# A change to a kernel

A Trainium2 kernel in Tile. Each change is traced through the code before it is run; then its result is given, and at the end why.

## The inputs

From the reference program:

~~~python
kernel_name = 'mk_cond_resid_d2_seqx_r4_e79b26'
~~~

The reference program's inputs, by name, type and shape:

~~~text
x: float32 [2, 1024, 256]
cond_1024: float32 [2, 256]
L0_cond_W_in: float32 [256, 256]
L0_cond_b_in: float32 [256]
L0_cond_Wih0: float32 [768, 256]
L0_cond_Whh0: float32 [768, 256]
L0_cond_bih0: float32 [768]
L0_cond_bhh0: float32 [768]
L0_cond_Wih1: float32 [768, 256]
L0_cond_Whh1: float32 [768, 256]
L0_cond_bih1: float32 [768]
L0_cond_bhh1: float32 [768]
L0_cond_W_out: float32 [256, 256]
L0_cond_b_out: float32 [256]
L0_cond_W_gate: float32 [256, 256]
L0_cond_b_gate: float32 [256]
L1_cond_router_W: float32 [512, 8]
L1_cond_router_bias: float32 [8]
L1_cond_w1: float32 [256, 512]
L1_cond_w3: float32 [256, 512]
L1_cond_w2: float32 [512, 256]
L1_cond_W1e: float32 [8, 256, 256]
L1_cond_W2e: float32 [8, 256, 256]
~~~

## The kernel

This version passes the check below.

~~~python
from contextlib import ExitStack
import concourse.bass as bass
import concourse.tile as tile
from concourse import mybir
from concourse.masks import make_identity
from concourse._compat import with_exitstack
FP = mybir.dt.float32
BF = mybir.dt.bfloat16
I32 = mybir.dt.int32
AF = mybir.ActivationFunctionType
ALU = mybir.AluOpType
AX = mybir.AxisListType
PSUM = bass.MemoryType.PSUM
P = 128
B = 2
T = 1024
D = 256
KD = D // P
N = B * T
HS = 512
KS = HS // P
E = 8
Q = 4
U = D // Q
R = P // Q
J = R // B
L = T // J
AHEAD = (64, 40)
TOL = 2.0**-19
TB = 512
NT = N // P
BIG = 3.0e38
B_IN, B_OUT, B_GATE, COND, RBIAS = 0, 2, 4, 6, 10
PACKED = 18
@with_exitstack
def gru_moe(ctx, tc, xT, vec, bias, w_in, wih0, whh0, wih1, whh1, w_out, w_gate, router, w1, w3, w2, w1e, w2e, out):
    nc = tc.nc
    const = ctx.enter_context(tc.tile_pool(name="const", bufs=1))
    def weights(src, k, m, name, queue):
        t = const.tile([P, k, m], FP, name=name)
        queue.dma_start(out=t, in_=src.rearrange("(k p) m -> p k m", p=P))
        return t
    vec_sb = const.tile([P, PACKED], FP, name="vec_sb")
    nc.sync.dma_start(out=vec_sb, in_=vec)
    w_in_sb = weights(w_in, KD, D, "w_in_sb", nc.sync)
    x_sb = const.tile([P, KD, N], FP, name="x_sb")
    xT_v = xT.rearrange("(k p) n -> p k n", p=P)
    for n0 in range(0, N, TB):
        for k in range(KD):
            nc.sync.dma_start(out=x_sb[:, k, n0 : n0 + TB], in_=xT_v[:, k, n0 : n0 + TB])
    gru = ExitStack()
    gru_only = gru.enter_context(tc.tile_pool(name="gru_only", bufs=1))
    with tc.tile_pool(name="setup", bufs=1) as setup:
        both = []
        for layer in range(2):
            t = setup.tile([P, 2, Q, 3, U], FP, name=f"both{layer}")
            nc.scalar.dma_start(
                out=t.rearrange("p i q g u -> p (i q g u)"), in_=bias[layer : layer + 1, :].to_broadcast([P, 2 * 3 * D])
            )
            both.append(t)
        wih0_sb = weights(wih0, KD, 3 * D, "wih0_sb", nc.scalar)
        whh0_sb = weights(whh0, KD, 3 * D, "whh0_sb", nc.scalar)
        wih1_sb = weights(wih1, KD, 3 * D, "wih1_sb", nc.scalar)
        whh1_sb = weights(whh1, KD, 3 * D, "whh1_sb", nc.scalar)
        w_gate_sb = weights(w_gate, KD, D, "w_gate_sb", nc.gpsimd)
        w_out_sb = weights(w_out, KD, D, "w_out_sb", nc.gpsimd)
        router_sb = weights(router, 2 * KD, E, "router_sb", nc.gpsimd)
        w1_sb = weights(w1, KD, HS, "w1_sb", nc.gpsimd)
        w3_sb = weights(w3, KD, HS, "w3_sb", nc.gpsimd)
        w2_sb = weights(w2, KS, D, "w2_sb", nc.gpsimd)
        w1e_sb = weights(w1e, E * KD, D, "w1e_sb", nc.gpsimd)
        w2e_sb = weights(w2e, E * KD, D, "w2e_sb", nc.gpsimd)
        ident = const.tile([P, P], FP, name="ident")
        make_identity(nc, ident)
        ones = const.tile([P, 1], FP, name="ones")
        nc.vector.memset(ones, 1.0)
        mix_bias = const.tile([P, KD, B], FP, name="mix_bias")
        for k in range(KD):
            nc.vector.tensor_scalar(
                mix_bias[:, k, :],
                vec_sb[:, COND + k * B : COND + (k + 1) * B],
                vec_sb[:, B_IN + k : B_IN + k + 1],
                None,
                ALU.add,
            )
        picks = gru_only.tile([P, R], BF, name="picks")
        nc.vector.memset(picks, 0.0)
        for i in range(3):
            nc.vector.memset(picks[32 * i : 32 * i + 1, :], 1.0)
        parts = []
        for layer in range(2):
            bt = setup.tile([P, Q, 4, U], FP, name=f"bt{layer}")
            nc.vector.tensor_copy(bt[:, :, 0, :], both[layer][:, 1, :, 2, :])
            nc.vector.tensor_tensor(bt[:, :, 1:3, :], both[layer][:, 0, :, 0:2, :], both[layer][:, 1, :, 0:2, :], ALU.add)
            nc.vector.tensor_copy(bt[:, :, 3, :], both[layer][:, 0, :, 2, :])
            part = gru_only.tile([P, Q, 4, U], BF, name=f"part{layer}")
            nc.gpsimd.memset(part, 0.0)
            for i in range(3):
                rounded = setup.tile([P, Q, 4, U], BF, name=f"rounded{layer}")
                nc.vector.tensor_copy(rounded, bt)
                at = slice(32 * i, 32 * i + 1)
                nc.vector.tensor_copy(part[at], rounded[at])
                if i < 2:
                    nc.vector.tensor_tensor(bt, bt, rounded, ALU.subtract)
            parts.append(part)
    wih_sb, whh_sb = (wih0_sb, wih1_sb), (whh0_sb, whh1_sb)
    mixed = gru_only.tile([P, KD, N], FP, name="mixed")
    hs = [pool.tile([P, KD, N], FP, name=f"h{layer}") for layer, pool in enumerate((gru_only, const))]
    gate = const.tile([P, KD, B], FP, name="gate")
    zero_state = gru_only.tile([P, KD, R], FP, name="zero_state")
    nc.vector.memset(zero_state, 0.0)
    zero_row = gru_only.tile([P, U], FP, name="zero_row")
    nc.vector.memset(zero_row, 0.0)
    def cols(i):
        return slice(R * i, R * (i + 1))
    with tc.tile_pool(name="step", bufs=3) as step_pool, tc.tile_pool(name="edge", bufs=1) as edge, tc.tile_pool(
        name="p_step", bufs=2, space=PSUM
    ) as p_step, tc.tile_pool(name="p_mix", bufs=2, space=PSUM) as p_mix:
        def mix(n0):
            for m in range(KD):
                ps = p_mix.tile([P, TB], FP, name="ps_mix")
                for k in range(KD):
                    nc.tensor.matmul(
                        out=ps,
                        lhsT=w_in_sb[:, k, m * P : (m + 1) * P],
                        rhs=x_sb[:, k, n0 : n0 + TB],
                        start=(k == 0),
                        stop=(k == KD - 1),
                    )
                of = ps.rearrange("p (s b j) -> p s b j", b=B, j=J)
                to = mixed[:, m, n0 : n0 + TB].rearrange("p (s b j) -> p s b j", b=B, j=J)
                for b in range(B):
                    nc.scalar.activation(to[:, :, b, :], of[:, :, b, :], AF.Tanh, bias=mix_bias[:, m, b : b + 1])
        sums = [None, None]
        rows = [None, None]
        def begin(layer, given):
            ps = sums[layer] = p_step.tile([P, 4 * U], FP, name=f"ps_step{layer}")
            for q in range(Q):
                nc.tensor.matmul(
                    out=ps[32 * q : 32 * (q + 1), :],
                    lhsT=picks,
                    rhs=parts[layer][:, q, :, :].rearrange("p g u -> p (g u)"),
                    start=True,
                    stop=False,
                    tile_position=(0, 32 * q),
                )
            for k in range(KD):
                for q in range(Q):
                    nc.tensor.matmul(
                        out=ps[32 * q : 32 * (q + 1), U : 4 * U],
                        lhsT=given(k),
                        rhs=wih_sb[layer][:, k, q * 3 * U : (q + 1) * 3 * U],
                        start=False,
                        stop=False,
                        tile_position=(0, 32 * q),
                    )
        def begin_at(layer, i):
            begin(layer, lambda k: (mixed, hs[0])[layer][:, k, cols(i)])
        def add_state(layer, state):
            ps = sums[layer]
            for k in range(KD):
                for q in range(Q):
                    nc.tensor.matmul(
                        out=ps[32 * q : 32 * (q + 1), 0 : 3 * U],
                        lhsT=state[:, k, :],
                        rhs=whh_sb[layer][:, k, q * 3 * U : (q + 1) * 3 * U],
                        start=False,
                        stop=(k == KD - 1),
                        tile_position=(0, 32 * q),
                    )
            return ps
        def finish(layer, ps, to):
            h = rows[layer]
            def new(name):
                return step_pool.tile([P, U], FP, name=f"{name}{layer}")
            r, z, a, s, n, zh, zn, row = (new(name) for name in ("r", "z", "a", "s", "n", "zh", "zn", "row"))
            nc.scalar.activation(r, ps[:, U : 2 * U], AF.Sigmoid)
            nc.scalar.activation(z, ps[:, 2 * U : 3 * U], AF.Sigmoid)
            nc.vector.tensor_tensor(a, ps[:, 0:U], r, ALU.mult)
            nc.vector.tensor_tensor(s, a, ps[:, 3 * U : 4 * U], ALU.add)
            nc.scalar.activation(n, s, AF.Tanh)
            nc.vector.tensor_tensor(zh, z, h, ALU.mult)
            nc.vector.scalar_tensor_tensor(zn, z, 1.0, n, ALU.subtract, ALU.mult)
            nc.vector.tensor_tensor(row, zh, zn, ALU.subtract)
            nc.vector.transpose(to, row)
            rows[layer] = row
        def shifted(layer, name):
            t = edge.tile([P, KD, R], FP, name=f"{name}{layer}")
            nc.gpsimd.memset(t, 0.0)
            end = hs[layer][:, :, cols(L - 1)]
            for b in range(B):
                nc.vector.tensor_copy(t[:, :, b * J + 1 : (b + 1) * J], end[:, :, b * J : (b + 1) * J - 1])
            return t
        def turned(state, name):
            t = edge.tile([P, U], FP, name=name)
            nc.vector.transpose(t, state.rearrange("p k r -> p (k r)"))
            return t
        starts, start_rows = [None, None], [None, None]
        def restart(layer):
            starts[layer] = shifted(layer, "start")
            start_rows[layer] = rows[layer] = turned(starts[layer], f"start_row{layer}")
        fits = []
        def compare(layer):
            end = shifted(layer, "end")
            off = edge.tile([P, KD, R], FP, name=f"off{layer}")
            nc.vector.tensor_tensor(off, end, starts[layer], ALU.subtract)
            off = turned(off, f"off_row{layer}")
            most = edge.tile([P, 2], FP, name=f"most{layer}")
            nc.vector.tensor_reduce(most[:, 0:1], off, AX.X, ALU.max, apply_absolute_value=True)
            nc.vector.tensor_reduce(most[:, 1:2], start_rows[layer], AX.X, ALU.max, apply_absolute_value=True)
            fit = edge.tile([P, 1], FP, name=f"fit{layer}")
            nc.vector.scalar_tensor_tensor(fit, most[:, 1:2], TOL, most[:, 0:1], ALU.mult, ALU.is_ge)
            fits.append(fit)
        mix(0)
        first = L - AHEAD[0]
        begin_at(0, first)
        state, rows[0] = zero_state, zero_row
        for i in range(first, L):
            ps = add_state(0, state)
            if (i + 1) % (TB // R) == TB // R // 2 and i + 1 < L - TB // R:
                mix((i // (TB // R) + 1) * TB)
            begin_at(0, (i + 1) % L)
            finish(0, ps, hs[0][:, :, cols(i)])
            state = hs[0][:, :, cols(i)]
        restart(0)
        state = starts[0]
        first = L - AHEAD[1]
        for i in range(L + 1):
            if i < L:
                ps = add_state(0, state)
            if i > first:
                begin_at(1, i - 1)
                ps1 = add_state(1, zero_state if i == first + 1 else hs[1][:, :, cols(i - 2)])
                if i == first + 1:
                    rows[1] = zero_row
            if i + 1 < L:
                begin_at(0, i + 1)
            if i < L:
                finish(0, ps, hs[0][:, :, cols(i)])
                state = hs[0][:, :, cols(i)]
            if i > first:
                finish(1, ps1, hs[1][:, :, cols(i - 1)])
        begin_at(1, 0)
        restart(1)
        compare(0)
        state = starts[1]
        for i in range(L):
            ps = add_state(1, state)
            if i + 1 < L:
                begin_at(1, i + 1)
            finish(1, ps, hs[1][:, :, cols(i)])
            state = hs[1][:, :, cols(i)]
        compare(1)
        ps = p_mix.tile([P, KD, B], FP, name="ps_gate", tag="ps_mix")
        for m in range(KD):
            for k in range(KD):
                nc.tensor.matmul(
                    out=ps[:, m, :],
                    lhsT=w_gate_sb[:, k, m * P : (m + 1) * P],
                    rhs=vec_sb[:, COND + k * B : COND + (k + 1) * B],
                    start=(k == 0),
                    stop=(k == KD - 1),
                )
        for m in range(KD):
            nc.scalar.activation(gate[:, m, :], ps[:, m, :], AF.Sigmoid, bias=vec_sb[:, B_GATE + m : B_GATE + m + 1])
        nc.vector.tensor_scalar(gate, gate, 1.0, None, ALU.add)
        fit = edge.tile([P, 1], FP, name="fit")
        nc.vector.tensor_tensor(fit, fits[0], fits[1], ALU.mult)
        ps = p_mix.tile([P, 1], FP, name="ps_fit", tag="ps_mix")
        nc.tensor.matmul(out=ps[0:1, :], lhsT=fit, rhs=ones, start=True, stop=True)
        count = edge.tile([P, 1], I32, name="count")
        nc.vector.tensor_copy(count[0:1, :], ps[0:1, :])
        n_fit = nc.values_load(count[0:1, 0:1], min_val=0, max_val=P)
        with tc.If(n_fit < P):
            turn_rows = [edge.tile([P, U], FP, name=f"turn_row{layer}") for layer in range(2)]
            turn_states = [edge.tile([P, KD, R], FP, name=f"turn_state{layer}") for layer in range(2)]
            column = edge.tile([P, KD, R], FP, name="column")
            for t in (*turn_rows, *turn_states, column):
                nc.vector.memset(t, 0.0)
            with tc.For_i(0, T, 1) as t:
                chunk = t >> (L.bit_length() - 1)
                chunk.max_val = J - 1
                at = (t & (L - 1)) * R + chunk
                for b in range(B):
                    for k in range(KD):
                        nc.vector.tensor_copy(column[:, k, b : b + 1], mixed[:, k, bass.ds(at + b * J, 1)])
                for layer in range(2):
                    begin(layer, lambda k: (column, turn_states[0])[layer][:, k, :])
                    ps = add_state(layer, turn_states[layer])
                    rows[layer] = turn_rows[layer]
                    finish(layer, ps, turn_states[layer])
                    nc.vector.tensor_copy(turn_rows[layer], rows[layer])
                for b in range(B):
                    for k in range(KD):
                        nc.vector.tensor_copy(hs[1][:, k, bass.ds(at + b * J, 1)], turn_states[1][:, k, b : b + 1])
    gru.close()
    post = ctx.enter_context(tc.tile_pool(name="post", bufs=1))
    x1 = post.tile([P, KD, N], FP, name="x1")
    hid = post.tile([P, KS, N], FP, name="hid")
    comb = post.tile([P, NT, E], FP, name="comb")
    cond_b = post.tile([P, KD, P // R, B, J], FP, name="cond_b")
    for k in range(KD):
        for b in range(B):
            at = COND + k * B + b
            nc.vector.tensor_copy(
                cond_b[:, k, :, b, :], vec_sb[:, at : at + 1].unsqueeze(2).to_broadcast([P, P // R, J])
            )
    with tc.tile_pool(name="wk", bufs=2) as wk, tc.tile_pool(name="route", bufs=1) as route, tc.tile_pool(
        name="p_x1", bufs=2, space=PSUM
    ) as p_x1, tc.tile_pool(name="p_ab", bufs=2, space=PSUM) as p_ab, tc.tile_pool(
        name="p_log", bufs=1, space=PSUM
    ) as p_log:
        logits = p_log.tile([P, NT, E], FP, name="logits")
        for blk in range(N // TB):
            n0 = blk * TB
            gated = wk.tile([P, KD, TB], FP, name="gated")
            for k in range(KD):
                nc.vector.tensor_tensor(
                    gated[:, k, :].rearrange("p (s b j) -> p s b j", b=B, j=J),
                    hs[1][:, k, n0 : n0 + TB].rearrange("p (s b j) -> p s b j", b=B, j=J),
                    gate[:, k, :].unsqueeze(1).unsqueeze(3).to_broadcast([P, TB // R, B, J]),
                    ALU.mult,
                )
            for m in range(KD):
                ps = p_x1.tile([P, TB], FP, name="ps_x1")
                for k in range(KD):
                    nc.tensor.matmul(
                        out=ps,
                        lhsT=w_out_sb[:, k, m * P : (m + 1) * P],
                        rhs=gated[:, k, :],
                        start=(k == 0),
                        stop=(k == KD - 1),
                    )
                nc.vector.scalar_tensor_tensor(
                    x1[:, m, n0 : n0 + TB],
                    ps,
                    vec_sb[:, B_OUT + m : B_OUT + m + 1],
                    x_sb[:, m, n0 : n0 + TB],
                    ALU.add,
                    ALU.add,
                )
            for j in range(n0 // P, (n0 + TB) // P):
                for k in range(2 * KD):
                    lhsT = (
                        x1[:, k, j * P : (j + 1) * P]
                        if k < KD
                        else cond_b[:, k - KD, :, :, :].rearrange("p s b j -> p (s b j)")
                    )
                    nc.tensor.matmul(
                        out=logits[:, j, :], lhsT=lhsT, rhs=router_sb[:, k, :], start=(k == 0), stop=(k == 2 * KD - 1)
                    )
            for m in range(KS):
                pa = p_ab.tile([P, TB], FP, name="pa")
                pb = p_ab.tile([P, TB], FP, name="pb")
                for w, ps in ((w1_sb, pa), (w3_sb, pb)):
                    for k in range(KD):
                        nc.tensor.matmul(
                            out=ps,
                            lhsT=w[:, k, m * P : (m + 1) * P],
                            rhs=x1[:, k, n0 : n0 + TB],
                            start=(k == 0),
                            stop=(k == KD - 1),
                        )
                sig = wk.tile([P, TB], FP, name="sig")
                nc.scalar.activation(sig, pa, AF.Sigmoid)
                silu = wk.tile([P, TB], FP, name="silu")
                nc.vector.tensor_tensor(silu, pa, sig, ALU.mult)
                nc.vector.tensor_tensor(hid[:, m, n0 : n0 + TB], silu, pb, ALU.mult)
        def rt(name, e=E):
            return route.tile([P, NT, e], FP, name=name)
        def wide(t):
            return t.to_broadcast([P, NT, E])
        iota = rt("iota")
        for e in range(E):
            nc.gpsimd.memset(iota[:, :, e : e + 1], float(e))
        s = rt("s")
        nc.scalar.activation(s, logits, AF.Sigmoid)
        sel = rt("sel")
        nc.vector.tensor_tensor(
            sel, s, vec_sb[:, RBIAS : RBIAS + E].unsqueeze(1).to_broadcast([P, NT, E]), ALU.add
        )
        chosen = []
        for i in range(2):
            top = rt(f"top{i}", 1)
            nc.vector.tensor_reduce(top, sel, AX.X, ALU.max)
            at = rt(f"at{i}")
            nc.vector.tensor_tensor(at, sel, wide(top), ALU.is_equal)
            place = rt(f"place{i}")
            nc.vector.scalar_tensor_tensor(place, iota, float(E), at, ALU.subtract, ALU.mult)
            first = rt(f"first{i}", 1)
            nc.vector.tensor_reduce(first, place, AX.X, ALU.min)
            nc.vector.tensor_scalar(first, first, float(E), None, ALU.add)
            one = rt(f"one{i}")
            nc.vector.tensor_tensor(one, iota, wide(first), ALU.is_equal)
            chosen.append(one)
            if i == 0:
                rest = rt("rest")
                nc.vector.scalar_tensor_tensor(rest, one, -BIG, sel, ALU.mult, ALU.add)
                sel = rest
        both = rt("both")
        nc.vector.tensor_tensor(both, chosen[0], chosen[1], ALU.add)
        s_sel = rt("s_sel")
        nc.vector.tensor_tensor(s_sel, s, both, ALU.mult)
        denom = rt("denom", 1)
        nc.vector.tensor_reduce(denom, s_sel, AX.X, ALU.add)
        large = rt("large", 1)
        nc.vector.tensor_scalar(large, denom, 1e-9, None, ALU.is_gt)
        rec = rt("rec", 1)
        nc.vector.tensor_scalar(rec, denom, 1e-9, None, ALU.add)
        nc.vector.reciprocal(rec, rec)
        nc.vector.tensor_tensor(rec, rec, large, ALU.mult)
        half = rt("half", 1)
        nc.vector.tensor_scalar(half, large, -0.5, 0.5, ALU.mult, ALU.add)
        share = rt("share")
        nc.vector.tensor_tensor(share, s_sel, wide(rec), ALU.mult)
        alike = rt("alike")
        nc.vector.tensor_tensor(alike, both, wide(half), ALU.mult)
        nc.vector.tensor_tensor(comb, share, alike, ALU.add)
    JB = TB // P
    with tc.tile_pool(name="he", bufs=2) as hep, tc.tile_pool(name="acc", bufs=2) as accp, tc.tile_pool(
        name="p_h", bufs=3, space=PSUM
    ) as p_h, tc.tile_pool(name="p_y", bufs=3, space=PSUM) as p_y, tc.tile_pool(
        name="p_t", bufs=2, space=PSUM
    ) as p_t:
        for blk in range(N // TB):
            n0 = blk * TB
            acc = accp.tile([P, JB, D], FP, name="acc")
            for j in range(JB):
                ps = p_y.tile([P, D], FP, name="ps_s", tag="ps_y")
                for k in range(KS):
                    nc.tensor.matmul(
                        out=ps,
                        lhsT=hid[:, k, n0 + j * P : n0 + (j + 1) * P],
                        rhs=w2_sb[:, k, :],
                        start=(k == 0),
                        stop=(k == KS - 1),
                    )
                nc.vector.tensor_copy(acc[:, j, :], ps)
            for e in range(E):
                he = hep.tile([P, KD, TB], FP, name="he")
                for m in range(KD):
                    ps = p_h.tile([P, TB], FP, name="ps_h")
                    for k in range(KD):
                        nc.tensor.matmul(
                            out=ps,
                            lhsT=w1e_sb[:, e * KD + k, m * P : (m + 1) * P],
                            rhs=x1[:, k, n0 : n0 + TB],
                            start=(k == 0),
                            stop=(k == KD - 1),
                        )
                    nc.scalar.activation(he[:, m, :], ps, AF.Gelu)
                for j in range(JB):
                    ps = p_y.tile([P, D], FP, name="ps_y")
                    for k in range(KD):
                        nc.tensor.matmul(
                            out=ps,
                            lhsT=he[:, k, j * P : (j + 1) * P],
                            rhs=w2e_sb[:, e * KD + k, :],
                            start=(k == 0),
                            stop=(k == KD - 1),
                        )
                    nc.vector.scalar_tensor_tensor(
                        acc[:, j, :], ps, comb[:, blk * JB + j, e : e + 1], acc[:, j, :], ALU.mult, ALU.add
                    )
            o = accp.tile([P, JB, D], FP, name="o")
            for j in range(JB):
                ps = p_t.tile([P, D], FP, name="ps_t")
                for k in range(KD):
                    nc.tensor.transpose(
                        ps[:, k * P : (k + 1) * P], x1[:, k, n0 + j * P : n0 + (j + 1) * P], ident
                    )
                nc.vector.scalar_tensor_tensor(o[:, j, :], acc[:, j, :], 1.0 / 3.0, ps, ALU.mult, ALU.add)
            nc.sync.dma_start(out=out[n0 : n0 + TB, :].rearrange("(j p) d -> p j d", p=P), in_=o)
def kernel(**inputs):
    import numpy as np
    import concourse.bacc as bacc
    from concourse.bass_utils import run_bass_kernel_spmd
    a = {name: np.asarray(v) for name, v in inputs.items()}
    def cols(v):
        return v.reshape(-1, P).T
    def quarters(v, order=(0, 1, 2)):
        return v.reshape(-1, 3, Q, U)[:, list(order)].swapaxes(1, 2).reshape(-1, 3 * D)
    def states(v):
        return v.reshape(Q, KD, R, -1).swapaxes(0, 1).reshape(D, -1)
    vec = np.concatenate(
        [cols(a["L0_cond_b_in"]), cols(a["L0_cond_b_out"]), cols(states(a["L0_cond_b_gate"]))]
        + [a["cond_1024"].reshape(B, KD, P).transpose(2, 1, 0).reshape(P, KD * B)]
        + [np.broadcast_to(a["L1_cond_router_bias"], (P, E))],
        axis=1,
    )
    def wih(i):
        return quarters(a[f"L0_cond_Wih{i}"].T)
    def whh(i):
        return states(quarters(a[f"L0_cond_Whh{i}"].T, (2, 0, 1)))
    bias = np.stack(
        [np.concatenate([quarters(a[f"L0_cond_b{n}{i}"]) for n in ("ih", "hh")], axis=1)[0] for i in range(2)]
    )
    given = {
        "xT": a["x"].reshape(B, J, L, D).transpose(3, 2, 0, 1).reshape(D, N),
        "vec": vec,
        "bias": bias,
        "w_in": a["L0_cond_W_in"].T,
        "wih0": wih(0),
        "whh0": whh(0),
        "wih1": states(wih(1)),
        "whh1": whh(1),
        "w_out": states(a["L0_cond_W_out"].T),
        "w_gate": states(a["L0_cond_W_gate"]).T,
        "router": a["L1_cond_router_W"],
        "w1": a["L1_cond_w1"],
        "w3": a["L1_cond_w3"],
        "w2": a["L1_cond_w2"],
        "w1e": a["L1_cond_W1e"].reshape(E * D, D),
        "w2e": a["L1_cond_W2e"].reshape(E * D, D),
    }
    nc = bacc.Bacc("TRN2", target_bir_lowering=False, num_devices=1)
    arrays, args = {}, []
    for name, v in given.items():
        v = np.ascontiguousarray(v)
        arrays[f"in_{name}"] = v
        args.append(nc.dram_tensor(f"in_{name}", v.shape, mybir.dt.from_np(v.dtype), kind="ExternalInput").ap())
    args.append(nc.dram_tensor("out_dram", (N, D), FP, kind="ExternalOutput").ap())
    with tile.TileContext(nc) as tc:
        gru_moe(tc, *args)
    r = run_bass_kernel_spmd(nc, [arrays], core_ids=[0])
    return r.results[0]["out_dram"].reshape(L, B, J, D).transpose(1, 2, 0, 3).reshape(B, T, D)
~~~

## The check

Each version is built for the chip and then run in the instruction-level simulator with its race detector on. The run must end, and the outputs must be finite and agree with the reference within bounds. A version can fail by a data race, a semaphore race, a deadlock, NaN or inf, wrong values, a read of memory that it has not written, or a refusal by the build. The simulator fills memory that was never written with NaN and refuses most reads of bytes that still belong to an earlier tile. Tile gives a tile its slot at its first write; tiles of one tag take their slots in the order in which the code first writes them, while other ready work may be reordered; a deadlock over slots is found when the kernel is built. The race detector takes semaphore waits and drains, with what follows from them, as order. Queue order serves between TensorE's matmuls and transposes, except in the row-tile case below; on another engine it does not order a compute instruction's write after an earlier compute instruction's read, whatever the distance. It also counts as data races, when nothing orders them, two engines on one PSUM bank and 32-partition quadrant, reads included; two matmuls from different row tiles of one tiling mode into one bank and quadrant; and two Pool instructions in which different Q7 cores both read or both write the same 16 partitions, the cores being counted from each operand's start partition. A wait on an engine's compute instruction covers its earlier compute instructions. Most reads of SBUF or PSUM bytes last written under another tensor's name are refused, padding included.

## Change 1, to the kernel above

~~~diff
--- before.py
+++ after.py
@@ -24,9 +24,11 @@
 U = D // Q
 R = P // Q
 J = R // B
-L = T // J
+G = 2
+S = T // J
+L = S // G
 AHEAD = (64, 40)
-TOL = 2.0**-19
+TOL = 2.0**-18
 TB = 512
 NT = N // P
 BIG = 3.0e38
@@ -114,7 +116,7 @@
     def cols(i):
         return slice(R * i, R * (i + 1))
     with tc.tile_pool(name="step", bufs=3) as step_pool, tc.tile_pool(name="edge", bufs=1) as edge, tc.tile_pool(
-        name="p_step", bufs=2, space=PSUM
+        name="p_step", bufs=1, space=PSUM
     ) as p_step, tc.tile_pool(name="p_mix", bufs=2, space=PSUM) as p_mix:
         def mix(n0):
             for m in range(KD):
@@ -131,10 +133,11 @@
                 to = mixed[:, m, n0 : n0 + TB].rearrange("p (s b j) -> p s b j", b=B, j=J)
                 for b in range(B):
                     nc.scalar.activation(to[:, :, b, :], of[:, :, b, :], AF.Tanh, bias=mix_bias[:, m, b : b + 1])
-        sums = [None, None]
-        rows = [None, None]
-        def begin(layer, given):
-            ps = sums[layer] = p_step.tile([P, 4 * U], FP, name=f"ps_step{layer}")
+        chains = [(layer, g) for layer in range(2) for g in range(G)]
+        sums, rows, states, starts, start_rows = ({} for _ in range(5))
+        def begin(chain, given):
+            layer = chain[0]
+            ps = sums[chain] = p_step.tile([P, 4 * U], FP, name="ps_step%d%d" % chain)
             for q in range(Q):
                 nc.tensor.matmul(
                     out=ps[32 * q : 32 * (q + 1), :],
@@ -154,25 +157,22 @@
                         stop=False,
                         tile_position=(0, 32 * q),
                     )
-        def begin_at(layer, i):
-            begin(layer, lambda k: (mixed, hs[0])[layer][:, k, cols(i)])
-        def add_state(layer, state):
-            ps = sums[layer]
+        def add_state(chain):
+            ps, layer = sums[chain], chain[0]
             for k in range(KD):
                 for q in range(Q):
                     nc.tensor.matmul(
                         out=ps[32 * q : 32 * (q + 1), 0 : 3 * U],
-                        lhsT=state[:, k, :],
+                        lhsT=states[chain][:, k, :],
                         rhs=whh_sb[layer][:, k, q * 3 * U : (q + 1) * 3 * U],
                         start=False,
                         stop=(k == KD - 1),
                         tile_position=(0, 32 * q),
                     )
-            return ps
-        def finish(layer, ps, to):
-            h = rows[layer]
+        def finish(chain, to):
+            ps, h = sums[chain], rows[chain]
             def new(name):
-                return step_pool.tile([P, U], FP, name=f"{name}{layer}")
+                return step_pool.tile([P, U], FP, name=name + "%d%d" % chain)
             r, z, a, s, n, zh, zn, row = (new(name) for name in ("r", "z", "a", "s", "n", "zh", "zn", "row"))
             nc.scalar.activation(r, ps[:, U : 2 * U], AF.Sigmoid)
             nc.scalar.activation(z, ps[:, 2 * U : 3 * U], AF.Sigmoid)
@@ -183,11 +183,15 @@
             nc.vector.scalar_tensor_tensor(zn, z, 1.0, n, ALU.subtract, ALU.mult)
             nc.vector.tensor_tensor(row, zh, zn, ALU.subtract)
             nc.vector.transpose(to, row)
-            rows[layer] = row
-        def shifted(layer, name):
-            t = edge.tile([P, KD, R], FP, name=f"{name}{layer}")
+            rows[chain], states[chain] = row, to
+        def given(chain, name):
+            layer, g = chain
+            t = edge.tile([P, KD, R], FP, name=name + "%d%d" % chain)
+            end = hs[layer][:, :, cols(((g - 1) % G + 1) * L - 1)]
+            if g:
+                nc.vector.tensor_copy(t, end)
+                return t
             nc.gpsimd.memset(t, 0.0)
-            end = hs[layer][:, :, cols(L - 1)]
             for b in range(B):
                 nc.vector.tensor_copy(t[:, :, b * J + 1 : (b + 1) * J], end[:, :, b * J : (b + 1) * J - 1])
             return t
@@ -195,62 +199,53 @@
             t = edge.tile([P, U], FP, name=name)
             nc.vector.transpose(t, state.rearrange("p k r -> p (k r)"))
             return t
-        starts, start_rows = [None, None], [None, None]
-        def restart(layer):
-            starts[layer] = shifted(layer, "start")
-            start_rows[layer] = rows[layer] = turned(starts[layer], f"start_row{layer}")
+        def fit(chain):
+            off = edge.tile([P, KD, R], FP, name="off%d%d" % chain)
+            nc.vector.tensor_tensor(off, given(chain, "end"), starts[chain], ALU.subtract)
+            off = turned(off, "off_row%d%d" % chain)
+            most = edge.tile([P, 2], FP, name="most%d%d" % chain)
+            nc.vector.tensor_reduce(most[:, 0:1], off, AX.X, ALU.max, apply_absolute_value=True)
+            nc.vector.tensor_reduce(most[:, 1:2], start_rows[chain], AX.X, ALU.max, apply_absolute_value=True)
+            t = edge.tile([P, 1], FP, name="fit%d%d" % chain)
+            nc.vector.scalar_tensor_tensor(t, most[:, 1:2], TOL, most[:, 0:1], ALU.mult, ALU.is_ge)
+            return t
+        def position(chain, tick):
+            return tick - AHEAD[0] - (L + 1) * chain[0]
+        def runs(chain, tick):
+            return -AHEAD[chain[0]] <= position(chain, tick) < L
+        def at(chain, tick):
+            return cols(chain[1] * L + position(chain, tick) % L)
+        def begin_at(chain, tick):
+            begin(chain, lambda k: (mixed, hs[0])[chain[0]][:, k, at(chain, tick)])
         fits = []
-        def compare(layer):
-            end = shifted(layer, "end")
-            off = edge.tile([P, KD, R], FP, name=f"off{layer}")
-            nc.vector.tensor_tensor(off, end, starts[layer], ALU.subtract)
-            off = turned(off, f"off_row{layer}")
-            most = edge.tile([P, 2], FP, name=f"most{layer}")
-            nc.vector.tensor_reduce(most[:, 0:1], off, AX.X, ALU.max, apply_absolute_value=True)
-            nc.vector.tensor_reduce(most[:, 1:2], start_rows[layer], AX.X, ALU.max, apply_absolute_value=True)
-            fit = edge.tile([P, 1], FP, name=f"fit{layer}")
-            nc.vector.scalar_tensor_tensor(fit, most[:, 1:2], TOL, most[:, 0:1], ALU.mult, ALU.is_ge)
-            fits.append(fit)
-        mix(0)
-        first = L - AHEAD[0]
-        begin_at(0, first)
-        state, rows[0] = zero_state, zero_row
-        for i in range(first, L):
-            ps = add_state(0, state)
-            if (i + 1) % (TB // R) == TB // R // 2 and i + 1 < L - TB // R:
-                mix((i // (TB // R) + 1) * TB)
-            begin_at(0, (i + 1) % L)
-            finish(0, ps, hs[0][:, :, cols(i)])
-            state = hs[0][:, :, cols(i)]
-        restart(0)
-        state = starts[0]
-        first = L - AHEAD[1]
-        for i in range(L + 1):
-            if i < L:
-                ps = add_state(0, state)
-            if i > first:
-                begin_at(1, i - 1)
-                ps1 = add_state(1, zero_state if i == first + 1 else hs[1][:, :, cols(i - 2)])
-                if i == first + 1:
-                    rows[1] = zero_row
-            if i + 1 < L:
-                begin_at(0, i + 1)
-            if i < L:
-                finish(0, ps, hs[0][:, :, cols(i)])
-                state = hs[0][:, :, cols(i)]
-            if i > first:
-                finish(1, ps1, hs[1][:, :, cols(i - 1)])
-        begin_at(1, 0)
-        restart(1)
-        compare(0)
-        state = starts[1]
-        for i in range(L):
-            ps = add_state(1, state)
-            if i + 1 < L:
-                begin_at(1, i + 1)
-            finish(1, ps, hs[1][:, :, cols(i)])
-            state = hs[1][:, :, cols(i)]
-        compare(1)
+        blocks = [g * L * R + i * TB for i in range(L * R // TB) for g in range(G)]
+        for n0 in blocks[:G]:
+            mix(n0)
+        blocks = blocks[G:]
+        last = None
+        for tick in range(AHEAD[0] + 2 * L + 1):
+            for chain in chains:
+                if runs(chain, tick) and position(chain, tick) % L == 0:
+                    starts[chain] = states[chain] = given(chain, "start")
+                    start_rows[chain] = rows[chain] = turned(starts[chain], "start_row%d%d" % chain)
+            now = [chain for chain in chains if runs(chain, tick)]
+            for chain in now:
+                if chain not in states:
+                    states[chain], rows[chain] = zero_state, zero_row
+                if chain not in sums:
+                    begin_at(chain, tick)
+                add_state(chain)
+                if last is not None and (runs(last[0], last[1])):
+                    begin_at(*last)
+                last = (chain, tick + 1)
+                finish(chain, hs[chain[0]][:, :, at(chain, tick)])
+            if blocks and tick % (TB // R) == TB // R // 4:
+                for n0 in blocks[:G]:
+                    mix(n0)
+                blocks = blocks[G:]
+            for layer in range(2):
+                if position((layer, 0), tick) == L - 1:
+                    fits += [fit((layer, g)) for g in range(G)]
         ps = p_mix.tile([P, KD, B], FP, name="ps_gate", tag="ps_mix")
         for m in range(KD):
             for k in range(KD):
@@ -264,10 +259,10 @@
         for m in range(KD):
             nc.scalar.activation(gate[:, m, :], ps[:, m, :], AF.Sigmoid, bias=vec_sb[:, B_GATE + m : B_GATE + m + 1])
         nc.vector.tensor_scalar(gate, gate, 1.0, None, ALU.add)
-        fit = edge.tile([P, 1], FP, name="fit")
-        nc.vector.tensor_tensor(fit, fits[0], fits[1], ALU.mult)
+        for t in fits[1:]:
+            nc.vector.tensor_tensor(fits[0], fits[0], t, ALU.mult)
         ps = p_mix.tile([P, 1], FP, name="ps_fit", tag="ps_mix")
-        nc.tensor.matmul(out=ps[0:1, :], lhsT=fit, rhs=ones, start=True, stop=True)
+        nc.tensor.matmul(out=ps[0:1, :], lhsT=fits[0], rhs=ones, start=True, stop=True)
         count = edge.tile([P, 1], I32, name="count")
         nc.vector.tensor_copy(count[0:1, :], ps[0:1, :])
         n_fit = nc.values_load(count[0:1, 0:1], min_val=0, max_val=P)
@@ -278,21 +273,22 @@
             for t in (*turn_rows, *turn_states, column):
                 nc.vector.memset(t, 0.0)
             with tc.For_i(0, T, 1) as t:
-                chunk = t >> (L.bit_length() - 1)
+                chunk = t >> (S.bit_length() - 1)
                 chunk.max_val = J - 1
-                at = (t & (L - 1)) * R + chunk
+                n = (t & (S - 1)) * R + chunk
                 for b in range(B):
                     for k in range(KD):
-                        nc.vector.tensor_copy(column[:, k, b : b + 1], mixed[:, k, bass.ds(at + b * J, 1)])
+                        nc.vector.tensor_copy(column[:, k, b : b + 1], mixed[:, k, bass.ds(n + b * J, 1)])
                 for layer in range(2):
-                    begin(layer, lambda k: (column, turn_states[0])[layer][:, k, :])
-                    ps = add_state(layer, turn_states[layer])
-                    rows[layer] = turn_rows[layer]
-                    finish(layer, ps, turn_states[layer])
-                    nc.vector.tensor_copy(turn_rows[layer], rows[layer])
+                    chain = (layer, 0)
+                    rows[chain], states[chain] = turn_rows[layer], turn_states[layer]
+                    begin(chain, lambda k: (column, turn_states[0])[layer][:, k, :])
+                    add_state(chain)
+                    finish(chain, turn_states[layer])
+                    nc.vector.tensor_copy(turn_rows[layer], rows[chain])
                 for b in range(B):
                     for k in range(KD):
-                        nc.vector.tensor_copy(hs[1][:, k, bass.ds(at + b * J, 1)], turn_states[1][:, k, b : b + 1])
+                        nc.vector.tensor_copy(hs[1][:, k, bass.ds(n + b * J, 1)], turn_states[1][:, k, b : b + 1])
     gru.close()
     post = ctx.enter_context(tc.tile_pool(name="post", bufs=1))
     x1 = post.tile([P, KD, N], FP, name="x1")
@@ -496,7 +492,7 @@
         [np.concatenate([quarters(a[f"L0_cond_b{n}{i}"]) for n in ("ih", "hh")], axis=1)[0] for i in range(2)]
     )
     given = {
-        "xT": a["x"].reshape(B, J, L, D).transpose(3, 2, 0, 1).reshape(D, N),
+        "xT": a["x"].reshape(B, J, S, D).transpose(3, 2, 0, 1).reshape(D, N),
         "vec": vec,
         "bias": bias,
         "w_in": a["L0_cond_W_in"].T,
@@ -523,4 +519,4 @@
     with tile.TileContext(nc) as tc:
         gru_moe(tc, *args)
     r = run_bass_kernel_spmd(nc, [arrays], core_ids=[0])
-    return r.results[0]["out_dram"].reshape(L, B, J, D).transpose(1, 2, 0, 3).reshape(B, T, D)
+    return r.results[0]["out_dram"].reshape(S, B, J, D).transpose(1, 2, 0, 3).reshape(B, T, D)
~~~

### Trace

1. The diff, hunk by hunk.
 - Constants: `G = 2`, `S = T // J`, `L = S // G`, and `TOL` doubled. With R = 32, B = 2 and J = 16 this gives S = 64 and L = 32.
 - Pools: `p_step` goes from `bufs=2` to `bufs=1`.
 - `chains` and `begin`: four chains `(layer, g)`, four PSUM tags `ps_step00` to `ps_step11`, and dicts for `sums`, `rows`, `states`, `starts`, `start_rows`.
 - `add_state` and `finish`: keyed by chain; `finish` sets `rows[chain], states[chain]`; the step tags are now per chain.
 - `given`: replaces `shifted`; reads the last column of the neighbouring segment of `hs[layer]`.
 - `fit`, `position`, `runs`, `at`, `begin_at`: a tick schedule replaces three loops.
 - Main loop: 129 ticks, with restart, steps, `mix` and fit inside.
 - Tail: `fits` multiplied in place; the fallback loop uses S and chain `(layer, 0)`; the host reshapes use S.

2. PSUM. Each `ps_step` tile is 4·64·4 = 1024 bytes and is padded to one bank. Four tags at one buffer make 4 banks, and `ps_mix` at two buffers makes 2. Six of eight banks are used, so it fits.

3. Single-buffered sums: can a `begin` wait for a release that is written later? The order is `add_state(chain)`, then `begin_at(*last)`, then `finish(chain, ...)`. At tick 0, chain (0,0) does begin, add and finish. Chain (0,1) then does begin and add, followed by `begin_at((0,0), 1)`, which needs `ps_step00` free. Its last reader was `finish((0,0))`, already written. In a middle tick such as 70, each chain's next begin again follows its own finish. The wait always points backwards, so no slot cycle appears.

4. SBUF growth. The step pool goes from 16 tags to 32 at 3 × 256 bytes, which is 12288 to 24576 bytes. Edge grows by a few KiB. The const tiles come to about 109 KB, gru_only to about 38 KB, step to 24.6 KB and edge to about 7 KB, so about 179 KB in all. The Trainium skill's SBUF page gives about 208 KiB usable, so space closes.

5. The schedule. `position(chain, tick)` is `tick - AHEAD[0] - (L + 1) * chain[0]`. For layer 0 it is tick − 64, and `runs` holds for −64 ≤ position < 32, so ticks 0 to 95. For layer 1 it is tick − 97, and `runs` holds from −40 to 31, so ticks 57 to 128. The range `AHEAD[0] + 2 * L + 1` is 129, so the last tick is 128 and layer 1 ends at position 31. The count is right.

6. `mix`. `blocks` is `[g * L * R + i * TB for i in range(2) for g in range(2)]`, that is 0, 1024, 512, 1536. The first two are mixed before tick 0. They hold columns 0–511 and 1024–1535, which are steps 0–15 of each segment. The other two are mixed when `tick % 16 == 4`, at tick 4, and are first needed at tick 16 (begin issued in tick 15 or 16). `mixed` is written before it is read.

7. Restart at tick 0. The test is `if runs(chain, tick) and position(chain, tick) % L == 0:`. For chain (0,0) at tick 0 the position is −64. `runs` gives −64 <= −64 < 32, which is true. In Python −64 % 32 is 0, so the second part is also true. The body therefore runs on the first tick for both layer-0 chains, and `given(chain, "start")` is called.
 Who writes the bytes that it reads? For (0,0), `end = hs[0][:, :, cols(((0 - 1) % 2 + 1) * 32 - 1)]`, which is cols(63), columns 2016 to 2047. It is copied by `nc.vector.tensor_copy(t[:, :, b * J + 1 : (b + 1) * J], end[...])`. For (0,1), `end` is cols(31), copied whole by `nc.vector.tensor_copy(t, end)`.
 The only writers of `hs[0]` are the transposes `nc.vector.transpose(to, row)` inside `finish`. No `finish` has been written yet, because the restart loop precedes the `now` loop at tick 0.

8. Could another line have filled `hs[0]`? It is created in `hs = [pool.tile(...) ...]` with no memset. The memsets nearby go to `zero_state` and `zero_row`. The step loop has `if chain not in states: states[chain], rows[chain] = zero_state, zero_row`, but step 7 has already put both layer-0 chains into `states`, so that branch is never taken for layer 0.
 Before the change, the first warm-up began at `first = L - AHEAD[0]` = 0 with `state, rows[0] = zero_state, zero_row`, and `restart(0)` came only after the loop. The suspicion therefore does not close: the copy reads `hs[0]` before any write, and Tile has not even given the tile a slot, since that happens at its first write.

9. Can scheduling move a later write ahead of it? The first writes to cols(63) and cols(31) come at position −33, tick 31. They descend from the state that this read produces, so no order supplies the bytes.

10. Does layer 1 have the same fault? It enters at position −40, and −40 % 32 = 24, so it takes the zero state through `not in states`. Its first restart is at position −32, tick 65, after positions −40 to −33 have written segment steps 24 to 31, including cols(31) and cols(63). That read is covered. Layer 0 at ticks 32 and 64 likewise reads columns written in the previous pass.

11. Layer 1's input. `begin_at` for layer 1 at position 0 reads `hs[0]` step 0, finally written at tick 64, and is issued by tick 97. At tick 57 step 24 was written by layer 0 at ticks 24 and 56. At position −32, tick 65, step 0 was written at tick 64. All are written under the name `hs[0]`.

12. Tail and fallback. `fits` gets two entries at tick 95 and two at tick 128, and the product over `fits[1:]` covers all four. In the fallback, `S.bit_length() - 1` is 6, so `chunk = t >> 6` stays at most 15 and `(t & 63) * 32 + chunk` matches the host layout `reshape(B, J, S, D)`. `rows` and `states` are set to written tiles before `begin`. These hunks close.

13. Weighing. The read of `hs[0]` at tick 0 is certain and comes at the start of the recurrence. Were it let through, NaN would enter the starting states, but the cause met first is the read of a tile that nothing has written. The other hunks close. The forecast is a failure by a read of unwritten memory, with NaN as the next most likely form.

Verdict before the run: it reads memory that it has not written, or goes out of bounds (chance of passing: 3 in 100).

### Result

The version read memory that it had not written, or went out of bounds.

~~~text
RuntimeError: Attempt to read data for sbuf tensor h0_156 (id: 38) accessed memory that's uninitialized
~~~

## Trying a fix

Step 7 found it: `h0_156` in the message is `hs[0]`, read by `given(chain, "start")` at tick 0, position −64. A repair can leave a chain's first tick to the zero-state branch. Requiring `chain in states` does that; the later restarts stay.

~~~diff
--- before.py
+++ after.py
@@ -226,5 +226,5 @@
         for tick in range(AHEAD[0] + 2 * L + 1):
             for chain in chains:
-                if runs(chain, tick) and position(chain, tick) % L == 0:
+                if chain in states and runs(chain, tick) and position(chain, tick) % L == 0:
                     starts[chain] = states[chain] = given(chain, "start")
                     start_rows[chain] = rows[chain] = turned(starts[chain], "start_row%d%d" % chain)
~~~

Both layer-0 chains now start from `zero_state` and `zero_row`. Their restarts fall at ticks 32 and 64, after cols(31) and cols(63) are written; layer 1 restarts at ticks 65 and 97, also covered. No tile is added, so the space totals stand. What remains is a fault hidden behind tick 0, in the slots of the `edge` tags written twice or in the fallback, but their waits all point backwards. A pass is likely. Chance of passing: 89 in 100.

The patched version passed the check.

The run confirms that no refused read of unwritten memory is left on the paths that it took and that the four chains build and run within bounds; the patched version was not run on a chip. The patch cures the fault: the first tick takes the zero branch, with no added order and nothing of the change given up. A guard that asks for `position(chain, tick) > -AHEAD[chain[0]]` would serve as well. Whether the run entered the fallback loop is not printed.

## Why change 1 failed

The rule, from the code and the check's description, is that bytes must be written before a copy such as `nc.vector.tensor_copy` reads them. In the passing kernel `restart(0)` followed a warm-up from `zero_state` that had filled `cols(L - 1)` of `hs[0]`.

A chip would start from whatever bytes lie there. Whether its output suffers is unclear: two warm-up passes of 32 steps follow, and a failed `fit` leads to the fallback loop, which rewrites `hs[1]`. Not run.

The trace in hindsight. Step 7 decided it, by evaluating the restart guard at the first tick and then looking for a writer of the tile; step 8 ruled out the zero branch, and step 9 a rescue by scheduling. These three hold. The patched version keeps the single-buffered sums, the `mix` schedule and the fallback, so the closures of steps 3 and 6 stand under the check; the fallback of step 12 was built, but whether the run entered it is not printed. The NaN consequence in step 13 is not run.

To carry over. When separate warm-up and restart loops are merged into one schedule with a modulo test, evaluate that test at the first tick of each chain: a warm-up length that is a multiple of the period (64 with L = 32) makes the restart fire before anything was written.
